# A change to a kernel

A Trainium2 kernel in raw Bass. Each change is traced through the code before it is run; then its result is given, and at the end why.

## The inputs

From the reference program:

~~~python
kernel_name = 'mk_conv_attn_hybrid_d2_conv_nhwc256_r4_432037'
~~~

The reference program's inputs, by name, type and shape:

~~~text
x: float32 [4, 16, 16, 64]
L0_conv_offset_w: float32 [3, 3, 64, 27]
L0_conv_offset_b: float32 [1, 1, 1, 27]
L0_conv_dcn_weight: float32 [64, 64, 3, 3]
L1_attn_w_qkv: float32 [768, 64]
L1_attn_w_out: float32 [64, 256]
L1_attn_b_out: float32 [64]
L1_attn_w1: float32 [256, 64]
L1_attn_wv: float32 [256, 64]
L1_attn_w2: float32 [64, 256]
L1_attn_ln1_g: float32 [64]
L1_attn_ln1_b: float32 [64]
L1_attn_ln2_g: float32 [64]
L1_attn_ln2_b: float32 [64]
L1_ffn_U_i: float32 [64, 64]
L1_ffn_V_i: float32 [64, 64]
L1_ffn_b_i: float32 [64]
L1_ffn_U_f: float32 [64, 64]
L1_ffn_V_f: float32 [64, 64]
L1_ffn_b_f: float32 [64]
L1_ffn_U_c: float32 [64, 64]
L1_ffn_V_c: float32 [64, 64]
L1_ffn_b_c: float32 [64]
L1_ffn_U_o: float32 [64, 64]
L1_ffn_V_o: float32 [64, 64]
L1_ffn_b_o: float32 [64]
~~~

## The kernel

This version passes the check below. Parts that the changes do not touch are left out, as marked.

~~~python
from contextlib import ExitStack
import numpy as np
import concourse.bass as bass
from concourse import mybir
F32 = mybir.dt.float32
BF16 = mybir.dt.bfloat16
ALU = mybir.AluOpType
ACT = mybir.ActivationFunctionType
AX = mybir.AxisListType
P = 128
B, SIDE, C = 4, 16, 64
N = SIDE * SIDE
TAPS = 9
OFFS = 3 * TAPS
OFFS2 = 2 * OFFS
ZC = TAPS * C // 2
HALVES = N // P
NHEADS, HD = 8, 32
HG = NHEADS * HD // P
HPG = NHEADS // HG
DFF = 256
FT = DFF // P
TT = 32
NT = N // TT
STEPS = TT
HC = C // 2
RING = 2 * STEPS
HATS_AT = 3
BATCH = 3
TOKENS_AT = (4, 7, 10)
CHANNELS_AT = (5, 8, 11)
KEYS_AT = (4, 7, 10)
VALUES_AT = (6, 9, 12)
SLOTS = 2 * BATCH
TURNS = 3
FIRST = -9
EXP_SHIFT = 20.0
HEADS = (11, 19)
FIRST_TILE_FROM = 18
PROJECT = 18
SUMMED = 21
WIDEN = 20
GELU = 20
PROJECTED = 19
GATED = 22
PRODUCT = 23
NARROW = 24
NARROWED = 26
STATS = (21, 26, 28)
AGGR = (22, 26, 29)
CENTRED = (24, 27)
SCALED = (25, 28, 30)
CELL_INPUT = 30
CELL_READY = 31
LEAD = 32
OUT_LAG = 2
GN_EPS = LN_EPS = 1e-5
COLS_LOAD = 4608
COLS_GROUPS = 4096
NS_STEP = 780
NS_FILL = 54
MOST = 3 * 512
COLS_EARLY = 512
NS_SCORES, NS_TURN, NS_WEIGH, NS_QUERIES = 570, 300, 320, 580
NS_PROJECT, NS_WIDEN, NS_NARROW, NS_INPUT, NS_PRELOAD, NS_STATES = 430, 545, 420, 140, 600, 210
K_ID, K_PAIR = 0, P
K_BASE = K_PAIR + P
K_GRID = K_BASE + HALVES * TAPS * 2
K_MASK = K_GRID + SIDE
K_END = K_MASK
CW_OW, CW_OB = 0, TAPS * OFFS2
CW_END = CW_OB + 1
AW_QKV, AW_OUT, AW_W1, AW_WV = 0, 768, 768 + HG * C, 768 + HG * C + DFF
AW_W2 = AW_WV + DFF
AW_BO = AW_W2 + FT * C
AW_END = AW_BO + 1
LW_V, LW_U, LW_END = 0, 3 * C, 6 * C
VEC_BO, VEC_G1, VEC_B1, VEC_G2, VEC_B2 = range(5)
def hybrid_kernel(nc, x_fm2, x_fm, conv_w, dcn_w, attn_w, lstm_w, vecs, consts, out):
    ctx = ExitStack()
    with ctx:
        def sb(name, shape, dt=F32):
            return ctx.enter_context(nc.sbuf_tensor(name, shape, dt))
        def bank(name):
            return ctx.enter_context(nc.psum_tensor(name, [P, 512], F32))
        def sem(name):
            return ctx.enter_context(nc.semaphore(name))
        X2 = sb("X2", [P, 2, N])
        X = sb("X", [C, B, N])
        CW = sb("CW", [P, CW_END])
        DW = sb("DW", [P, 2, TAPS * C])
        AW = sb("AW", [P, AW_END])
        LW = sb("LW", [C + 1, LW_END])
        VEC = sb("VEC", [P, 5, C])
        K = sb("K", [P, K_END])
        ident = K[:, K_ID:K_ID + P]
        pair = K[:, K_PAIR:K_PAIR + P]
        base = K[:, K_BASE:K_GRID].rearrange("p (h k d) -> p h k d", h=2, d=2)
        grid = K[:, K_GRID:K_GRID + SIDE]
        OW = CW[:, CW_OW:CW_OB].rearrange("p (t o) -> p t o", t=TAPS)
        OB = CW[0:OFFS2, CW_OB:CW_OB + 1]
        gstat = sb("gstat", [P, 2, 6])
        gmv = sb("gmv", [P, 2, 2])
        gsq = sb("gsq", [P, 2, 1])
        gme = sb("gme", [P, 2, 2])
        gvar = sb("gvar", [P, 2, 1])
        grs = sb("grs", [P, 2, 1])
        XN = sb("XN", [P, 2, SIDE + 2, SIDE + 2])
        XC = sb("XC", [P, 2, N])
        OM = sb("OM", [OFFS2, 2, N])
        POS = sb("POS", [P, 2, B, TAPS, HALVES])
        MK = sb("MK", [P, B, TAPS, HALVES])
        HAT = sb("HAT", [P, 2, B, TAPS, HALVES, SIDE])
        A = sb("A", [P, SLOTS, HALVES, N])
        AT = sb("AT", [P, SLOTS, 2, HALVES, P])
        Z = sb("Z", [P, 2, B, TAPS, C])
        T0F = sb("T0F", [C, B, N])
        T0 = sb("T0", [P, NT, C])
        st0 = sb("st0", [P, B, HALVES, 6])
        mv0 = sb("mv0", [P, B, HALVES, 2])
        rs0 = sb("rs0", [P, B, HALVES])
        T0T = sb("T0T", [P, B, HALVES, C])
        YT = sb("YT", [P, B, HALVES, 2, C])
        Y = sb("Y", [P, NT, C])
        YB = sb("YB", [P, NT, C])
        TB = sb("TB", [P, NT, C])
        YF = sb("YF", [P, B, N])
        KF = sb("KF", [P, HG, B, N])
        V = sb("V", [P, B, HALVES, NHEADS * HD])
        QS = sb("QS", [P, HG, B, TT])
        nmax = sb("nmax", [P, 2])
        rinv = sb("rinv", [P, 2])
        E = sb("E", [P, 2, N])
        ET = sb("ET", [P, 2, HALVES, P])
        O = sb("O", [P, HG, TT, B])
        AY = sb("AY", [P, P])
        R1 = sb("R1", [P, C])
        R2 = sb("R2", [P, C])
        X1 = sb("X1", [P, C])
        GE = sb("GE", [P, FT, P])
        FF = sb("FF", [P, FT, P])
        st = sb("st", [P, 3, 6])
        mv = sb("mv", [P, 3, 2])
        rs = sb("rs", [P, 3, 1])
        half_neg = sb("half_neg", [P, NT])
        T1 = sb("T1", [P, NT, C])
        LN3 = sb("LN3", [P, C])
        XT = sb("XT", [C + 1, NT, TT, B])
        VW = sb("VW", [P, 3, C])
        UW = sb("UW", [C + 1, 3, C])
        H = sb("H", [P, RING, B])
        SU = sb("SU", [C, B, 3])
        TO = sb("TO", [C, B])
        OUT = sb("OUT", [P, 2, C])
        FB = sb("FB", [P, 512], BF16)
        banks = [bank(f"bank{i}") for i in range(8)]
        b_misc, b_om, b_omt = banks[0], banks[1], banks[2]
        b_z = banks[3:8] + banks[0:1]
        b_at = banks[1:3] + banks[0:1]
        b_cv = banks[4:6]
        b_x, b_y, b_k = banks[3], banks[6], banks[7]
        b_c0, b_c1, b_cs, b_s0, b_s1, b_et, b_pv, b_t = banks
        b_cell = [b_c0, b_c1]
        b_s = [b_s0, b_s1]
        b_s_first = [b_s1, b_c1]
        b_et_first, b_pv_first = b_cs, b_c0
        CS = b_cs[C:P, 0:3 * B].rearrange("p (b q) -> p b q", q=3)
        TC = b_cs[C:P, 3 * B:4 * B]
        GT = b_cs[0:C, 0:3 * B].rearrange("p (b q) -> p b q", q=3)
        ld_x, ld_x1, ld_cw, ld_dw, ld_aw, ld_lw, ld_k, ld_v, zeroed, fb_zero, cs_zero = (sem(n) for n in (
            "ld_x", "ld_x1", "ld_cw", "ld_dw", "ld_aw", "ld_lw", "ld_k", "ld_v", "zeroed", "fb_zero", "cs_zero"))
        v_link = sem("v_link")
        p_link = sem("p_link")
        gn_sent, gn_avg, gn_var, gn_rs, xn_done, xc_done = (sem(n) for n in (
            "gn_sent", "gn_avg", "gn_var", "gn_rs", "xn_done", "xc_done"))
        om_mm, om_low, om_sb, omt_done, mask_act, dist, hat_abs, hat_act = (sem(n) for n in (
            "om_mm", "om_low", "om_sb", "omt_done", "mask_act", "dist", "hat_abs", "hat_act"))
# ... lines 178 to 197 left out
        GROUPS = [(b, k) for b in range(B) for k in range(TAPS)]
        UNITS = [(hg, b) for hg in range(HG) for b in range(B)]
        NU = len(UNITS)
        LAST = NT * STEPS
        def start(m):
            return m * STEPS - LEAD
        def at(g):
            return [(m, g - start(m)) for m in range(NT) if (FIRST if m else FIRST_TILE_FROM) <= g - start(m) < LEAD]
        def leaving(g):
            m, o = divmod(g - OUT_LAG, STEPS)
            return m - 1 if o == 0 and 1 <= m <= NT else None
        SCORES_AT = [-3] + [2 * u - 1 for u in range(1, NU)]
        EXP_AT = [2 * u for u in range(NU)]
        SUM_AT = [2 * u + 1 for u in range(NU)]
        TURN_AT = [2 * u + 2 for u in range(NU)]
        TURNED_AT = [2 * u + 3 for u in range(NU)]
        WEIGH_AT = [2 * u + 4 for u in range(NU)]
        def queries_at(m):
            return -6 if m == 1 else -9
        EVERY = range(start(0) + FIRST_TILE_FROM, LAST + OUT_LAG + 2)
        def unit(m, u):
            return UNITS[u] if m else (u % HG, u // HG)
        def score_bank(m, u):
            return (b_s if m else b_s_first)[u % 2]
        def sum_of(m, u):
            return score_bank(m, u)[:, N:N + 1]
        def queries_ready(m):
            return B + m
        def gate_out(m, gate, rows, cols):
            half, place = ((0, 0), (0, P), (C, 0))[gate]
            return b_cell[m % 2][half + rows.start:half + rows.stop, place + cols.start:place + cols.stop]
        @block.sync
        def _(sp):
            sp.dma_start(X2[:], x_fm2).then_inc(ld_x, 16)
            sp.dma_start(CW[:], conv_w).then_inc(ld_cw, 16)
            sp.dma_start(DW[:], dcn_w).then_inc(ld_dw, 16)
            sp.dma_start(AW[:], attn_w).then_inc(ld_aw, 16)
            sp.dma_start(VEC[:], vecs.rearrange("(o v) c -> o v c", o=1).to_broadcast([P, 5, C])).then_inc(ld_v, 16)
            for b in range(B):
                sp.wait_ge(t0_sb, b + 1)
                for q in range(P // TT):
                    sp.dma_start(T0[b:P:B, q::P // TT, :], T0T[TT * q:TT * (q + 1), b, :, :]).then_inc(t0_moved, 16)
                sp.wait_ge(y_done, b + 1)
                for q in range(P // TT):
                    sp.dma_start(Y[b:P:B, q::P // TT, :], YT[TT * q:TT * (q + 1), b, :, 0, :]).then_inc(y_moved, 16)
            for m in range(NT):
                sp.wait_ge(out_add, m + 1)
                if m >= 1:
                    sp.wait_ge(stored, 16 * m)
                sp.dma_start(out[m], OUT[:, m % 2, :]).then_inc(stored, 16)
            sp.wait_ge(stored, NT * 16)
        @block.gpsimd
        def _(pool):
            def link(ins, n=[0]):
                n[0] += 1
                ins.then_inc(p_link, 1)
                pool.wait_ge(p_link, n[0])
            nc.gpsimd.memset(XN[:], 0.0).then_inc(zeroed, 1)
            nc.gpsimd.memset(half_neg[:], -0.5).then_inc(zeroed, 1)
            nc.gpsimd.memset(H[:], 0.0).then_inc(zeroed, 1)
            nc.gpsimd.memset(VW[:], 0.0).then_inc(zeroed, 1)
            nc.gpsimd.memset(XT[:], 1.0).then_inc(zeroed, 1)
            nc.gpsimd.memset(SU[:], 1.0).then_inc(zeroed, 1)
            nc.gpsimd.memset(AY[:], 0.0).then_inc(zeroed, 1)
            pool.wait_ge(gn_var, 1)
            link(nc.gpsimd.tensor_scalar(gvar[:], gvar[:], GN_EPS, None, ALU.add))
            nc.gpsimd.tensor_tensor(grs[:, :, 0], gvar[:, :, 0], half_neg[:, 0:2], ALU.pow).then_inc(gn_rs, 1)
            pool.wait_ge(ld_lw, 16)
            for g, s in ((0, 0.5), (1, 1.0), (2, 0.5)):
                nc.gpsimd.tensor_scalar(VW[0:C, g, :], LW[0:C, LW_V + C * g:LW_V + C * (g + 1)], 0.5 * s, None,
                                        ALU.mult).then_inc(lw_done, 1)
                nc.gpsimd.tensor_scalar(UW[:, g, :], LW[:, LW_U + C * g:LW_U + C * (g + 1)], s, None,
                                        ALU.mult).then_inc(lw_done, 1)
            def first_root(b):
                pool.wait_ge(ln0_mv, b + 1)
                link(nc.gpsimd.tensor_scalar(rs0[:, b, :], mv0[:, b, :, 1], LN_EPS, None, ALU.add))
                nc.gpsimd.tensor_tensor(rs0[:, b, :], rs0[:, b, :], half_neg[:, 0:HALVES], ALU.pow).then_inc(ln0_rs, 1)
            def residuals():
                pool.wait_ge(ld_v, 16)
                pool.wait_ge(y_moved, 16 * B * P // TT)
                nc.gpsimd.tensor_tensor(YB[:], Y[:], VEC[:, VEC_BO:VEC_BO + 1, :].to_broadcast([P, NT, C]),
                                        ALU.add).then_inc(yb_done, 1)
                pool.wait_ge(t0_moved, 16 * B * P // TT)
                nc.gpsimd.tensor_tensor(TB[:], T0[:], VEC[:, VEC_B2:VEC_B2 + 1, :].to_broadcast([P, NT, C]),
                                        ALU.add).then_inc(yb_done, 1)
            def inverse_root(m, j):
                i = 3 * m + j + 1
                pool.wait_ge(t_mv, i)
                nc.gpsimd.tensor_scalar(rs[:, j, :], mv[:, j, 1:2], LN_EPS, None, ALU.add).then_inc(tp_link, 1)
                pool.wait_ge(tp_link, i)
                nc.gpsimd.tensor_tensor(rs[:, j, :], rs[:, j, :], half_neg[:, 0:1], ALU.pow).then_inc(t_rs, 1)
            def normalised(m, u):
                i = NU * m + u
                pool.wait_ge(e_inv, i + 1)
                nc.gpsimd.tensor_scalar(E[:, i % 2, :], E[:, i % 2, :], rinv[:, i % 2:i % 2 + 1], 1.0, ALU.mult, ALU.mult
                                        ).then_inc(e_norm, 1)
            for b in range(B - 1):
                first_root(b)
            normalised(0, 0)
            first_root(B - 1)
            for u in range(1, NU - 2):
                normalised(0, u)
            residuals()
            for g in EVERY:
                for m, o in at(g):
                    if m > 0 and o in SUM_AT:
                        normalised(m, SUM_AT.index(o))
                    if o in AGGR:
                        inverse_root(m, AGGR.index(o))
        @block.tensor
        def _(pe):
            def fill(cols, idle):
                while cols >= 128:
                    n = min(cols, 512)
                    nc.tensor.matmul(idle[:, 0:n], FB[:, 0:P], FB[:, 0:n], start=True, stop=True)
                    cols -= n
            pe.wait_ge(fb_zero, 1)
            fill(COLS_LOAD, banks[7])
            pe.wait_ge(ld_k, 16)
            pe.wait_ge(gn_sent, 2)
            nc.tensor.matmul(b_misc[:, 0:4], pair, gme[:].rearrange("p j s -> p (j s)"),
                             start=True, stop=True).then_inc(gn_avg, 1)
            fill(COLS_GROUPS, banks[7])
            pe.wait_ge(ld_cw, 16)
            pe.wait_ge(xn_done, 2)
            for t in range(TAPS):
                dy, dx = t // 3, t % 3
                r = slice(C * (t % 2), C * (t % 2) + OFFS2)
                mm = nc.tensor.matmul(b_om[r, :].rearrange("p (j y x) -> p j y x", j=2, y=SIDE), OW[:, t, :],
                                      XN[:, :, dy:dy + SIDE, dx:dx + SIDE], start=(t < 2), stop=(t >= TAPS - 2))
            mm.then_inc(om_mm, 1)
            def z(i):
                b, pt = divmod(i, 2)
                if i >= 3:
                    pe.wait_ge(z_sb, 2 * (i - 2))
                for m in range(2):
                    nc.tensor.matmul(b_z[2 * (i % 3) + m][:, 0:ZC],
                                     XC[:, b // 2, P * pt:P * (pt + 1)], DW[:, b % 2, ZC * m:ZC * (m + 1)],
                                     start=True, stop=True).then_inc(z_mm, 1)
            pe.wait_ge(ld_dw, 16)
            pe.wait_ge(xc_done, 2)
            z(0)
            for i in range(4):
                j, h = divmod(i, 2)
                if h == 0:
                    pe.wait_ge(om_sb, j + 1)
                mm = nc.tensor.transpose(b_omt[:, OFFS2 * i:OFFS2 * (i + 1)], OM[:, j, P * h:P * (h + 1)],
                                         ident[0:OFFS2, 0:OFFS2])
            mm.then_inc(omt_done, 1)
            for i in range(1, 2 * B):
                z(i)
            def turn(g):
                pe.wait_ge(a_done, g + 1)
                if g == 0:
                    pe.wait_ge(dist, 1)
                if g == 2:
                    pe.wait_ge(z_sb, 4 * B)
                elif g >= TURNS:
                    pe.wait_ge(at_sb, g - TURNS + 1)
                for pt in range(2):
                    for h in range(HALVES):
                        q = 2 * pt + h
                        mm = nc.tensor.transpose(b_at[g % TURNS][:, P * q:P * (q + 1)],
                                                 A[:, g % SLOTS, h, P * pt:P * (pt + 1)], ident)
                mm.then_inc(at_mm, 1)
            def gather(g):
                b, k = GROUPS[g]
                pe.wait_ge(at_sb, g + 1)
                if k == 0 and b >= 2:
                    pe.wait_ge(t0f_done, 2 * (b - 1))
                for pt in range(2):
                    mm = nc.tensor.matmul(b_cv[b % 2][C * pt:C * (pt + 1), 0:N], Z[:, pt, b, k, :],
                                          AT[:, g % SLOTS, pt, :, :], start=(k == 0), stop=(k == TAPS - 1))
                mm.then_inc(cv_mm, 1)
            def tokens(b):
                pe.wait_ge(t0f_done, 2 * (b + 1))
                if b == 0:
                    pe.wait_ge(z_sb, 4 * B)
                else:
                    pe.wait_ge(yf_done, b)
                for h in range(HALVES):
                    mm = nc.tensor.transpose(b_x[:, C * h:C * (h + 1)], T0F[:, b, P * h:P * (h + 1)], ident[0:C, 0:C])
                mm.then_inc(t0_mm, 1)
            def channels(b):
                pe.wait_ge(y_done, b + 1)
                for h in range(HALVES):
                    mm = nc.tensor.transpose(b_x[:, P * h:P * (h + 1)], YT[:, b, h, :, :].rearrange("p d c -> p (d c)"),
                                             ident)
                mm.then_inc(yt_mm, 1)
            def keys_queries(b):
# ... lines 388 to 393 left out
                for hg in range(HG):
                    r = slice(C * hg, C * (hg + 1))
                    nc.tensor.matmul((b_y, b_k)[hg][:, 0:N], AW[r, AW_QKV + 256 + P * hg:AW_QKV + 256 + P * (hg + 1)],
                                     YF[r, b, :], start=True, stop=True).then_inc(k_mm, 1)
                for hg in range(HG):
                    r = slice(C * hg, C * (hg + 1))
                    mm = nc.tensor.matmul((b_y, b_k)[hg][:, N:N + TT], AW[r, AW_QKV + P * hg:AW_QKV + P * (hg + 1)],
                                          YF[r, b, 0:TT], start=True, stop=True)
                mm.then_inc(q_mm, 1)
            def values(b):
                pe.wait_ge(k_sb, 2 * (b + 1))
                pe.wait_ge(q_done, b + 1)
                for h in range(HALVES):
                    r = slice(C * h, C * (h + 1))
                    mm = nc.tensor.matmul((b_y, b_k)[h][:, 0:256], YF[r, b, P * h:P * (h + 1)],
                                          AW[r, AW_QKV + 512:AW_QKV + 768], start=True, stop=True)
                mm.then_inc(v_mm, 1)
            def queries(m):
                pe.wait_ge(et_sb, NU * m)
                pe.wait_ge(r_done, 2 * m - 1)
                for hg in range(HG):
                    mm = nc.tensor.matmul(b_et[:, P * hg:P * (hg + 1)], AW[0:C, AW_QKV + P * hg:AW_QKV + P * (hg + 1)],
                                          YF[0:C, :, TT * m:TT * (m + 1)], start=True, stop=True)
                mm.then_inc(q_mm, 1)
            def scores(m, u):
# ... lines 419 to 431 left out
                for h in range(HPG):
                    r = slice(HD * h, HD * (h + 1))
                    mm = nc.tensor.matmul(score_bank(m, u)[r, 0:N], QS[r, hg, b, :], KF[r, hg, b, :], start=True, stop=True)
                mm.then_inc(s_mm, 1)
            def turn_probs(m, u):
# ... lines 437 to 445 left out
                for h in range(HALVES):
                    mm = nc.tensor.transpose((b_et if m else b_et_first)[:, P * h:P * (h + 1)],
                                             E[:, i % 2, P * h:P * (h + 1)], ident)
                mm.then_inc(et_mm, 1)
            def weigh(m, u):
# ... lines 451 to 459 left out
                for half in range(HALVES):
                    for h in range(HPG):
                        r = slice(HD * h, HD * (h + 1))
                        c = slice(P * hg + HD * h, P * hg + HD * (h + 1))
                        mm = nc.tensor.matmul((b_pv if m else b_pv_first)[r, P * hg + TT * b:P * hg + TT * (b + 1)],
                                              V[:, b, half, c], ET[:, i % 2, half, TT * h:TT * (h + 1)],
                                              start=(half == 0), stop=(half == HALVES - 1), skip_group_check=True)
                mm.then_inc(pv_mm, 1)
            for j in range(len(GROUPS) // BATCH + 1):
# ... lines 469 to 513 left out
            def project_turned(m, hg):
                pe.wait_ge(o_done, HG * m + hg + 1)
                if hg == 0 and m >= 1:
                    pe.wait_ge(xt_done, m)
                if hg == 0 and m >= 2:
                    pe.wait_ge(out_add, m - 1)
                mm = nc.tensor.matmul(b_t[0:C, 0:P], AW[:, AW_OUT + C * hg:AW_OUT + C * (hg + 1)],
                                      O[:, hg, :, :].rearrange("p t b -> p (t b)"), start=(hg == 0), stop=(hg == HG - 1),
                                      skip_group_check=True)
                if hg == HG - 1:
                    mm.then_inc(yf_mm, 1)
            def project(m, hg):
                pe.wait_ge(o_done, HG * m + hg + 1)
                mm = nc.tensor.matmul(b_et[:, 0:C], O[:, hg, :, :].rearrange("p t b -> p (t b)"),
                                      AW[:, AW_OUT + C * hg:AW_OUT + C * (hg + 1)], start=(hg == 0), stop=(hg == HG - 1),
                                      skip_group_check=True)
                if hg == HG - 1:
                    mm.then_inc(y_mm, 1)
            def widen(m, part):
                dst = (b_t, b_pv)[part]
                pe.wait_ge(ay_done, m + 1)
                for j in range(FT):
                    w = AW_W1 + P * (FT * part + j)
                    mm = nc.tensor.matmul(dst[:, P * j:P * (j + 1)], AW[:, w:w + P], AY[:], start=True, stop=True)
                mm.then_inc(h_mm, 1)
            def narrow(m):
                pe.wait_ge(ff_done, m + 1)
                for j in range(FT):
                    mm = nc.tensor.matmul(b_t[:, 0:C], FF[:, j, :], AW[:, AW_W2 + C * j:AW_W2 + C * (j + 1)],
                                          start=(j == 0), stop=(j == FT - 1))
                mm.then_inc(ff_mm, 1)
            def turn_input(m):
                pe.wait_ge(ln3_done, m + 1)
                nc.tensor.transpose(b_t[0:C, 0:P], LN3[:], ident).then_inc(xt_mm, 1)
            def turn_states(m):
                pe.wait_ge(h_done, STEPS * (m + 1))
                pe.wait_ge(xt_done, min(m + 2, NT))
                r = slice(STEPS * (m % 2), STEPS * (m % 2) + STEPS)
                nc.tensor.transpose(b_t[:, 0:C], H[0:C, r, :].rearrange("p s b -> p (s b)"), ident[0:C, 0:C]
                                    ).then_inc(out_mm, 1)
            def preload(m):
                pe.wait_ge(xt_done, m + 1)
                if m >= 2:
                    pe.wait_ge(gates, STEPS * (m - 1))
                    pe.wait_ge(o_gate, STEPS * (m - 1))
                else:
                    pe.wait_ge(lw_done, 6)
                    pe.wait_ge(zeroed, 7)
                for gate in range(3):
                    nc.tensor.matmul(gate_out(m, gate, slice(0, C), slice(0, P)), UW[:, gate, :],
                                     XT[:, m, :, :].rearrange("p s b -> p (s b)"), start=(gate != 1), stop=True,
                                     skip_group_check=True)
            def planned(g):
                ns = 0
                for m, o in at(g):
                    ns += NS_QUERIES * (o == queries_at(m)) + NS_SCORES * (o in SCORES_AT) + NS_WEIGH * (o in WEIGH_AT)
                    ns += NS_TURN * (o in TURN_AT) + NS_PROJECT * (o in (PROJECT, PROJECT + 1)) + NS_PROJECT // 2 * (o == PROJECT + 2)
                    ns += NS_WIDEN * (o in (WIDEN, WIDEN + 1)) + NS_NARROW * (o == NARROW)
                    ns += NS_INPUT * (o == CELL_INPUT) + NS_PRELOAD * (o == CELL_READY)
                return ns + NS_STATES * (leaving(g) is not None)
            def beside(g):
                for m, o in at(g):
# ... lines 576 to 598 left out
                    if o == NARROW:
                        narrow(m)
                if leaving(g) is not None:
                    turn_states(leaving(g))
            def gate_sums(m, s, gate):
                for r in (slice(0, HC), slice(HC, C)):
                    mm = nc.tensor.matmul(gate_out(m, gate, r, slice(B * s, B * (s + 1))), VW[0:C, gate, r],
                                          H[0:C, (STEPS * m + s - 1) % RING, :], start=False, stop=True,
                                          skip_group_check=True)
                return mm
            for g in EVERY:
# ... lines 610 to 625 left out
        def _(act):
# ... lines 627 to 630 left out
            act.wait_ge(gn_rs, 1)
            act.wait_ge(xn_done, 2)
            for j in range(2):
                nc.scalar.copy(XC[:, j, :].rearrange("p (y x) -> p y x", y=SIDE), XN[:, j, 1:SIDE + 1, 1:SIDE + 1]
                               ).then_inc(xc_done, 1)
            def z_out(i):
                b, pt = divmod(i, 2)
                for m in range(2):
                    act.wait_ge(z_mm, 2 * i + m + 1)
                    nc.scalar.copy(Z[:, pt, b, :, :].rearrange("p k f -> p (k f)")[:, ZC * m:ZC * (m + 1)],
                                   b_z[2 * (i % 3) + m][:, 0:ZC]).then_inc(z_sb, 1)
# ... lines 642 to 651 left out
            def hats_abs(b):
                v = HAT[:, :, b, :, :, :].rearrange("p d k h v -> p d (k h v)")
                act.wait_ge(dist, b + 1)
                nc.scalar.activation(v, v, ACT.Abs).then_inc(hat_abs, 1)
            def hats_relu(b):
                v = HAT[:, :, b, :, :, :].rearrange("p d k h v -> p d (k h v)")
                act.wait_ge(hat_abs, b + 1)
                nc.scalar.activation(v, v, ACT.Relu, bias=1.0, scale=-1.0).then_inc(hat_act, 1)
# ... lines 660 to 665 left out
            def tokens_out(b):
                act.wait_ge(t0_mm, b + 1)
                act.wait_ge(ln0_st, b + 1)
                nc.scalar.copy(T0T[:, b, :, :].rearrange("p h c -> p (h c)"), b_x[:, 0:P]).then_inc(t0_sb, 1)
            def channels_out(b):
                act.wait_ge(yt_mm, b + 1)
                nc.scalar.copy(YF[:, b, :], b_x[:, 0:N]).then_inc(yf_done, 1)
            def keys_out(b):
                for hg in range(HG):
                    act.wait_ge(k_mm, 2 * b + hg + 1)
                    if hg == 0:
                        act.wait_ge(q_done, b + 1)
                    nc.scalar.copy(KF[:, hg, b, :], (b_y, b_k)[hg][:, 0:N]).then_inc(k_sb, 1)
            def values_out(b):
                act.wait_ge(v_mm, b + 1)
                for h in range(HALVES):
                    nc.scalar.copy(V[:, b, h, :], (b_y, b_k)[h][:, 0:256]).then_inc(v_sb, 1)
            def exponents(m, u):
                i = NU * m + u
                act.wait_ge(s_max, i + 1)
                if i >= 2:
                    act.wait_ge(et_mm, i - 1)
                nc.scalar.activation(E[:, i % 2, :], score_bank(m, u)[:, 0:N], ACT.Sigmoid, bias=nmax[:, i % 2:i % 2 + 1],
                                     accum_out=sum_of(m, u)).then_inc(e_done, 1)
            def turned(m, u):
                i = NU * m + u
                act.wait_ge(et_mm, i + 1)
                if i >= 2:
                    act.wait_ge(pv_mm, i - 1)
                nc.scalar.copy(ET[:, i % 2, :, :].rearrange("p h q -> p (h q)"), (b_et if m else b_et_first)[:, 0:N]
                               ).then_inc(et_sb, 1)
# ... lines 697 to 724 left out
            exponents(0, 3)
            turned(0, 2)
            keys_out(3)
            exponents(0, 4)
            values_out(3)
            turned(0, 3)
            exponents(0, 5)
            turned(0, 4)
            exponents(0, 6)
            turned(0, 5)
            exponents(0, 7)
            turned(0, 6)
            turned(0, 7)
            def queries_out(m):
                act.wait_ge(q_mm, B + m)
                act.wait_ge(s_mm, NU * m)
                nc.scalar.mul(QS[:].rearrange("p g b t -> p (g b t)"), b_et[:, 0:2 * P], HD ** -0.5).then_inc(q_done, 1)
            def gelu(m):
                act.wait_ge(h_mm, 2 * m + 1)
                ge = GE[:].rearrange("p j q -> p (j q)")
                nc.scalar.activation(ge, b_t[:, 0:FT * P], ACT.Erf, scale=2 ** -0.5).then_inc(ge_done, 1)
            act.wait_ge(zeroed, 7)
            for g in EVERY:
                if 0 <= g < LAST:
                    m, s = divmod(g, STEPS)
                    act.wait_ge(ig_mm, g + 1)
                    nc.scalar.activation(GT[:, :, 1:3].rearrange("p b g -> p g b"),
                                         b_cell[m % 2][0:C, 0:2 * P].rearrange("p (g s b) -> p g s b", g=2, b=B)[:, :, s, :],
                                         ACT.Tanh).then_inc(gates, 1)
                    act.wait_ge(o_mm, g + 1)
                    nc.scalar.activation(TO[:], gate_out(m, 2, slice(0, C), slice(B * s, B * (s + 1))), ACT.Tanh
                                         ).then_inc(o_gate, 1)
                    act.wait_ge(cell, g + 1)
                    nc.scalar.activation(TC, CS[:, :, 2], ACT.Tanh, scale=0.5).then_inc(tanh_c, 1)
                for m, o in at(g):
                    if m > 0 and o == queries_at(m) + 1:
                        queries_out(m)
                    if m > 0 and o in EXP_AT:
                        exponents(m, EXP_AT.index(o))
                    if m > 0 and o in TURNED_AT:
                        turned(m, TURNED_AT.index(o))
                    if o == PROJECTED:
                        act.wait_ge(yf_mm, m + 1)
                        nc.scalar.activation(AY[0:C, :], b_t[0:C, 0:P], ACT.Identity, bias=AW[0:C, AW_BO:AW_BO + 1]
                                             ).then_inc(ay_done, 1)
                    if o == GELU:
                        gelu(m)
        @block.vector
        def _(dve):
            def link(ins, n=[0]):
                n[0] += 1
                ins.then_inc(v_link, 1)
                dve.wait_ge(v_link, n[0])
            nc.vector.memset(FB[:], 0.0).then_inc(fb_zero, 1)
            dve.wait_ge(ld_x, 16)
            for j in range(2):
                ins = nc.vector.bn_stats(gstat[:, j, :], X2[:, j, :])
            link(ins)
            for j in range(2):
                ins = nc.vector.bn_aggr(gmv[:, j, :], gstat[:, j, :])
            link(ins)
            nc.vector.tensor_copy(gme[:, :, 0:1], gmv[:, :, 0:1]).then_inc(gn_sent, 1)
            link(nc.vector.tensor_tensor(gsq[:], gmv[:, :, 0:1], gmv[:, :, 0:1], ALU.mult))
            nc.vector.tensor_tensor(gme[:, :, 1:2], gsq[:], gmv[:, :, 1:2], ALU.add).then_inc(gn_sent, 1)
            dve.wait_ge(gn_avg, 1)
            link(nc.vector.tensor_copy(gmv[:].rearrange("p j s -> p (j s)"), b_misc[:, 0:4]))
            link(nc.vector.tensor_tensor(gsq[:], gmv[:, :, 0:1], gmv[:, :, 0:1], ALU.mult))
            nc.vector.tensor_tensor(gvar[:], gmv[:, :, 1:2], gsq[:], ALU.subtract).then_inc(gn_var, 1)
            dve.wait_ge(zeroed, 7)
            dve.wait_ge(gn_rs, 1)
            for j in range(2):
                nc.vector.tensor_scalar(XN[:, j, 1:SIDE + 1, 1:SIDE + 1],
                                        X2[:, j, :].rearrange("p (y x) -> p y x", y=SIDE),
                                        gmv[:, j, 0:1], grs[:, j, :], ALU.subtract, ALU.mult).then_inc(xn_done, 1)
            for j in range(2):
                dve.wait_ge(om_low, j + 1)
                nc.vector.tensor_tensor(OM[:, j, :], b_om[C:C + OFFS2, N * j:N * (j + 1)], OM[:, j, :], ALU.add
                                        ).then_inc(om_sb, 1)
            dve.wait_ge(ld_k, 16)
            dve.wait_ge(omt_done, 1)
            dve.wait_ge(mask_act, 4)
            for i in range(4):
                j, h = divmod(i, 2)
                src = b_omt[:, OFFS2 * i:OFFS2 * (i + 1)].rearrange("p (b o) -> p b o", b=2)[:, :, 0:18].rearrange(
                    "p b (k d) -> p b k d", d=2)
                for bb in range(2):
                    ins = nc.vector.tensor_tensor(POS[:, :, 2 * j + bb, :, h].rearrange("p d k -> p k d"),
                                                  src[:, bb], base[:, h], ALU.add)
            link(ins)
            pos = POS[:].rearrange("p d b k h -> p (d b k h)")
            nc.vector.tensor_scalar(MK[:], MK[:], 0.5, 0.5, ALU.mult, ALU.add)
            link(nc.vector.tensor_scalar(pos, pos, 0.0, float(SIDE + 1), ALU.max, ALU.min))
            def distances(b):
                kh = TAPS * HALVES
                p_b = POS[:, :, b, :, :].rearrange("p d k h -> p d (k h)")
                nc.vector.tensor_tensor(HAT[:, :, b, :, :, :].rearrange("p d k h v -> p d (k h) v"),
                                        p_b[:, :, :, None].to_broadcast([P, 2, kh, SIDE]),
                                        grid[:, None, None, :].to_broadcast([P, 2, kh, SIDE]),
                                        ALU.subtract).then_inc(dist, 1)
            def masked(b):
                dve.wait_ge(hat_act, b + 1)
                v = HAT[:, 0, b, :, :, :].rearrange("p k h v -> p (k h) v")
                m = MK[:, b, :, :].rearrange("p k h -> p (k h)")
                link(nc.vector.tensor_tensor(v, v, m[:, :, None].to_broadcast([P, TAPS * HALVES, SIDE]), ALU.mult))
            def sampled(b):
                dve.wait_ge(cv_mm, TAPS * (b + 1))
                if b == 0:
                    dve.wait_ge(ld_x1, 16)
                low, high = (b_cv[b % 2][C * i:C * (i + 1), 0:N] for i in range(2))
                nc.vector.tensor_tensor(T0F[:, b, :], low, X[:, b, :], ALU.add).then_inc(t0f_done, 1)
                dve.wait_ge(t0f_done, 2 * b + 1)
                nc.vector.tensor_tensor(T0F[:, b, :], high, T0F[:, b, :], ALU.add).then_inc(t0f_done, 1)
            def token_stats(b):
                dve.wait_ge(t0_mm, b + 1)
                for h in range(HALVES):
                    ins = nc.vector.bn_stats(st0[:, b, h, :], b_x[:, C * h:C * (h + 1)])
                ins.then_inc(ln0_st, 1)
                dve.wait_ge(ln0_st, b + 1)
                for h in range(HALVES):
                    ins = nc.vector.bn_aggr(mv0[:, b, h, :], st0[:, b, h, :])
                ins.then_inc(ln0_mv, 1)
            def token_norm(b):
                dve.wait_ge(ln0_rs, b + 1)
                dve.wait_ge(t0_sb, b + 1)
                for h in range(HALVES):
                    ins = nc.vector.tensor_scalar(YT[:, b, h, :, :], T0T[:, b, h, None, :].to_broadcast([P, 2, C]),
                                                  mv0[:, b, h, 0:1], rs0[:, b, h:h + 1], ALU.subtract, ALU.mult)
                ins.then_inc(y_done, 1)
            def first_queries(b):
                dve.wait_ge(q_mm, b + 1)
                for hg in range(HG):
                    ins = nc.vector.tensor_scalar(QS[:, hg, b, :], (b_y, b_k)[hg][:, N:N + TT], HD ** -0.5, None, ALU.mult)
                ins.then_inc(q_done, 1)
            def largest(m, u):
                i = NU * m + u
                dve.wait_ge(s_mm, i + 1)
                nc.vector.tensor_reduce(nmax[:, i % 2:i % 2 + 1], score_bank(m, u)[:, 0:N], AX.X, ALU.max, negate=True
                                        ).then_inc(s_neg, 1)
            def shifted(m, u):
                i = NU * m + u
                dve.wait_ge(s_neg, i + 1)
                nc.vector.tensor_scalar(nmax[:, i % 2:i % 2 + 1], nmax[:, i % 2:i % 2 + 1], EXP_SHIFT, None, ALU.subtract
                                        ).then_inc(s_max, 1)
            def inverse_sum(m, u):
                i = NU * m + u
                dve.wait_ge(e_done, i + 1)
                if i >= 2:
                    dve.wait_ge(e_norm, i - 1 - (0 if m == 0 else 2))
                nc.vector.reciprocal(rinv[:, i % 2:i % 2 + 1], sum_of(m, u)).then_inc(e_inv, 1)
            def normalised(u):
                dve.wait_ge(e_inv, u + 1)
                nc.vector.tensor_scalar(E[:, u % 2, :], E[:, u % 2, :], rinv[:, u % 2:u % 2 + 1], None, ALU.mult
                                        ).then_inc(e_first, 1)
            distances(0)
            distances(1)
            for g, (b, k) in enumerate(GROUPS):
# ... lines 881 to 887 left out
                nc.vector.tensor_tensor(A[:, g % SLOTS, :, :].rearrange("p h (y x) -> p h y x", y=SIDE),
                                        HAT[:, 0, b, k, :, :, None].to_broadcast(sh),
                                        HAT[:, 1, b, k, :, None, :].to_broadcast(sh), ALU.mult).then_inc(a_done, 1)
                j, last = divmod(g, BATCH)
                if last == BATCH - 1 and j in TOKENS_AT:
# ... lines 893 to 931 left out
            def heads_out(m, hg):
                dve.wait_ge(pv_mm, NU * m + B * (hg + 1) if m else NU)
                if m >= 1:
                    dve.wait_ge(y_mm, m)
                nc.vector.tensor_copy(O[:, hg, :, :].rearrange("p t b -> p b t"),
                                      (b_pv if m else b_pv_first)[:, P * hg:P * (hg + 1)].rearrange("p (b t) -> p b t", b=B)).then_inc(o_done, 1)
            def norm_stats(m, j, src):
                nc.vector.bn_stats(st[:, j, :], src).then_inc(st_done, 1)
            def norm_aggr(m, j):
                dve.wait_ge(st_done, 3 * m + j + 1)
                nc.vector.bn_aggr(mv[:, j, :], st[:, j, :]).then_inc(t_mv, 1)
            def norm_apply(m, j, dst, src):
                dve.wait_ge(t_rs, 3 * m + j + 1)
                return nc.vector.tensor_scalar(dst, src, mv[:, j, 0:1], rs[:, j, :], ALU.subtract, ALU.mult)
            def centre(m, j, r, gain):
                dve.wait_ge(t_mv, 3 * m + j + 1)
                nc.vector.scalar_tensor_tensor(out=r, in0=r, scalar=mv[:, j, 0:1], in1=VEC[:, gain, :],
                                               op0=ALU.subtract, op1=ALU.mult).then_inc(centred, 1)
            def scale(m, j, dst, r, bias):
                dve.wait_ge(centred, 2 * m + j + 1)
                dve.wait_ge(t_rs, 3 * m + j + 1)
                return nc.vector.scalar_tensor_tensor(out=dst, in0=r, scalar=rs[:, j, :], in1=bias,
                                                      op0=ALU.mult, op1=ALU.add)
            def beside_gates(g):
                for m, o in at(g):
# ... lines 957 to 966 left out
                    if o == SUMMED:
                        dve.wait_ge(y_mm, m + 1)
                        if m == 0:
                            dve.wait_ge(yb_done, 1)
                        nc.vector.tensor_tensor(R1[:], b_et[:, 0:C], YB[:, m, :], ALU.add).then_inc(r_done, 1)
                    if m == 0 and o == AGGR[0]:
                        norm_aggr(m, 0)
                    if o == GATED:
                        ge = GE[:].rearrange("p j q -> p (j q)")
                        dve.wait_ge(ge_done, m + 1)
                        nc.vector.scalar_tensor_tensor(out=ge, in0=ge, scalar=1.0, in1=b_t[:, 0:FT * P],
                                                       op0=ALU.add, op1=ALU.mult).then_inc(gated, 1)
                    if o == CENTRED[0]:
                        centre(m, 0, R1[:], VEC_G1)
                    if o == SCALED[0]:
                        scale(m, 0, X1[:], R1[:], VEC[:, VEC_B1, :]).then_inc(x1_done, 1)
                    if o == PRODUCT:
                        dve.wait_ge(gated, m + 1)
                        dve.wait_ge(h_mm, 2 * m + 2)
                        nc.vector.tensor_tensor(FF[:].rearrange("p j q -> p (j q)"), b_pv[:, 0:FT * P],
                                                GE[:].rearrange("p j q -> p (j q)"), ALU.mult).then_inc(ff_done, 1)
                    if o == NARROWED:
                        dve.wait_ge(ff_mm, m + 1)
                        dve.wait_ge(x1_done, m + 1)
                        nc.vector.scalar_tensor_tensor(out=R2[:], in0=b_t[:, 0:C], scalar=0.5, in1=X1[:],
                                                       op0=ALU.mult, op1=ALU.add).then_inc(r_done, 1)
                    if o == STATS[1]:
                        dve.wait_ge(r_done, 2 * m + 2)
# ... lines 995 to 1005 left out
                    if o == CELL_READY:
                        dve.wait_ge(xt_mm, m + 1)
                        nc.vector.tensor_copy(XT[0:C, m, :, :].rearrange("p t b -> p (t b)"), b_t[0:C, 0:P]
                                              ).then_inc(xt_done, 1)
                if leaving(g - 1) is not None:
                    m = leaving(g - 1)
                    dve.wait_ge(out_mm, m + 1)
                    if m >= 2:
                        dve.wait_ge(stored, 16 * (m - 1))
                    nc.vector.scalar_tensor_tensor(out=OUT[:, m % 2, :], in0=b_t[:, 0:C], scalar=0.5, in1=T1[:, m, :],
                                                   op0=ALU.mult, op1=ALU.add).then_inc(out_add, 1)
            def beside_tanh(g):
                for m, o in at(g):
# ... lines 1019 to 1032 left out
            for g in EVERY:
                cell_step = 0 <= g < LAST
                if cell_step:
# ... lines 1036 to 1039 left out
                    nc.vector.scalar_tensor_tensor(out=SU[:, :, 2], in0=H[0:C, (g - 1) % RING, :], scalar=0.5,
                                                   in1=CS[:, :, 2], op0=ALU.mult, op1=ALU.mult).then_inc(u_done, 1)
                beside_gates(g)
                if cell_step:
                    dve.wait_ge(gates, g + 1)
                    dve.wait_ge(u_done, g + 1)
                    nc.vector.tensor_tensor_scan(CS.rearrange("p b q -> p (b q)"),
                                                 GT.rearrange("p b q -> p (b q)"),
                                                 SU[:].rearrange("p b q -> p (b q)"), 0.0,
                                                 op0=ALU.mult, op1=ALU.add).then_inc(cell, 1)
                beside_tanh(g)
                if cell_step:
# ... lines 1052 to 1055 left out
                    nc.vector.scalar_tensor_tensor(out=H[0:C, g % RING, :], in0=TO[:], scalar=1.0, in1=TC,
                                                   op0=ALU.add, op1=ALU.mult).then_inc(h_done, 1)
def shape_constants():
    k = np.zeros((P, K_END), np.float32)
    p = np.arange(P)
    k[p, K_ID + p] = 1.0
    k[:, K_PAIR:K_PAIR + P] = np.where(p[:, None] // 2 == p[None, :] // 2, 0.5, 0.0)
    base = np.zeros((P, HALVES, TAPS, 2), np.float32)
    for h in range(HALVES):
# ... lines 1065 to 1105 left out
def kernel(**inputs):
    import concourse.bacc as _bacc
    from concourse.bass_utils import run_bass_kernel_spmd as _run
    nc = _bacc.Bacc("TRN2", target_bir_lowering=False, num_devices=1)
    arrays = packed(inputs)
    args = [nc.dram_tensor(f"in_{n}", a.shape, F32, kind="ExternalInput").ap() for n, a in arrays.items()]
    out = nc.dram_tensor("out_0_dram", (NT, P, C), F32, kind="ExternalOutput").ap()
    hybrid_kernel(nc, *args, out)
    r = _run(nc, [{f"in_{n}": a for n, a in arrays.items()}], core_ids=[0])
    tiles = r.results[0]["out_0_dram"].reshape(NT, TT, B, C)
    return tiles.transpose(2, 0, 1, 3).reshape(B, SIDE, SIDE, C)
~~~

## The check

Each version is built for the chip and then run in the instruction-level simulator with its race detector on. The run must end, and the outputs must be finite and agree with the reference within bounds. A version can fail by a data race, a semaphore race, a deadlock, NaN or inf, wrong values, a read of memory that it has not written, or a refusal by the build. The simulator fills memory that was never written with NaN and refuses most reads of bytes that still belong to an earlier tile. The race detector takes semaphore waits and drains, with what follows from them, as order. Queue order serves between TensorE's matmuls and transposes, except in the row-tile case below; on another engine it does not order a compute instruction's write after an earlier compute instruction's read, whatever the distance. It also counts as data races, when nothing orders them, two engines on one PSUM bank and 32-partition quadrant, reads included; two matmuls from different row tiles of one tiling mode into one bank and quadrant; and two Pool instructions in which different Q7 cores both read or both write the same 16 partitions, the cores being counted from each operand's start partition. A wait on an engine's compute instruction covers its earlier compute instructions. Most reads of SBUF or PSUM bytes last written under another tensor's name are refused, padding included.

## Change 1, to the kernel above

~~~diff
--- before.py
+++ after.py
@@ -102,7 +102,8 @@
         gstat = sb("gstat", [P, 2, 6])
         gmv = sb("gmv", [P, 2, 2])
         gsq = sb("gsq", [P, 2, 1])
-        gme = sb("gme", [P, 2, 2])
+        gneg = sb("gneg", [P, 2])
+        gavg = sb("gavg", [P, 2])
         gvar = sb("gvar", [P, 2, 1])
         grs = sb("grs", [P, 2, 1])
         XN = sb("XN", [P, 2, SIDE + 2, SIDE + 2])
@@ -260,7 +261,6 @@
             nc.gpsimd.memset(SU[:], 1.0).then_inc(zeroed, 1)
             nc.gpsimd.memset(AY[:], 0.0).then_inc(zeroed, 1)
             pool.wait_ge(gn_var, 1)
-            link(nc.gpsimd.tensor_scalar(gvar[:], gvar[:], GN_EPS, None, ALU.add))
             nc.gpsimd.tensor_tensor(grs[:, :, 0], gvar[:, :, 0], half_neg[:, 0:2], ALU.pow).then_inc(gn_rs, 1)
             pool.wait_ge(ld_lw, 16)
             for g, s in ((0, 0.5), (1, 1.0), (2, 0.5)):
@@ -314,9 +314,11 @@
             pe.wait_ge(fb_zero, 1)
             fill(COLS_LOAD, banks[7])
             pe.wait_ge(ld_k, 16)
+            pe.wait_ge(gn_sent, 1)
+            nc.tensor.matmul(b_misc[:, 0:2], pair, gmv[:, :, 0], start=True, stop=True)
+            nc.tensor.matmul(b_misc[:, 2:4], pair, gmv[:, :, 1], start=True, stop=False)
             pe.wait_ge(gn_sent, 2)
-            nc.tensor.matmul(b_misc[:, 0:4], pair, gme[:].rearrange("p j s -> p (j s)"),
-                             start=True, stop=True).then_inc(gn_avg, 1)
+            nc.tensor.matmul(b_misc[:, 2:4], pair, gsq[:, :, 0], start=False, stop=True).then_inc(gn_avg, 1)
             fill(COLS_GROUPS, banks[7])
             pe.wait_ge(ld_cw, 16)
             pe.wait_ge(xn_done, 2)
@@ -782,20 +784,24 @@
             link(ins)
             for j in range(2):
                 ins = nc.vector.bn_aggr(gmv[:, j, :], gstat[:, j, :])
-            link(ins)
-            nc.vector.tensor_copy(gme[:, :, 0:1], gmv[:, :, 0:1]).then_inc(gn_sent, 1)
-            link(nc.vector.tensor_tensor(gsq[:], gmv[:, :, 0:1], gmv[:, :, 0:1], ALU.mult))
-            nc.vector.tensor_tensor(gme[:, :, 1:2], gsq[:], gmv[:, :, 1:2], ALU.add).then_inc(gn_sent, 1)
+            ins.then_inc(gn_sent, 1)
+            dve.wait_ge(gn_sent, 1)
+            for j in range(2):
+                ins = nc.vector.tensor_scalar(gsq[:, j, :], gmv[:, j, 0:1], gmv[:, j, 0:1], GN_EPS, ALU.mult, ALU.add)
+            ins.then_inc(gn_sent, 1)
             dve.wait_ge(gn_avg, 1)
-            link(nc.vector.tensor_copy(gmv[:].rearrange("p j s -> p (j s)"), b_misc[:, 0:4]))
-            link(nc.vector.tensor_tensor(gsq[:], gmv[:, :, 0:1], gmv[:, :, 0:1], ALU.mult))
-            nc.vector.tensor_tensor(gvar[:], gmv[:, :, 1:2], gsq[:], ALU.subtract).then_inc(gn_var, 1)
+            nc.vector.tensor_scalar(gneg[:], b_misc[:, 0:2], -1.0, None, ALU.mult)
+            link(nc.vector.tensor_copy(gavg[:], b_misc[:, 0:2]))
+            for j in range(2):
+                ins = nc.vector.scalar_tensor_tensor(out=gvar[:, j, :], in0=gneg[:, j:j + 1], scalar=gavg[:, j:j + 1],
+                                                     in1=b_misc[:, 2 + j:3 + j], op0=ALU.mult, op1=ALU.add)
+            ins.then_inc(gn_var, 1)
             dve.wait_ge(zeroed, 7)
             dve.wait_ge(gn_rs, 1)
             for j in range(2):
                 nc.vector.tensor_scalar(XN[:, j, 1:SIDE + 1, 1:SIDE + 1],
                                         X2[:, j, :].rearrange("p (y x) -> p y x", y=SIDE),
-                                        gmv[:, j, 0:1], grs[:, j, :], ALU.subtract, ALU.mult).then_inc(xn_done, 1)
+                                        gneg[:, j:j + 1], grs[:, j, :], ALU.add, ALU.mult).then_inc(xn_done, 1)
             for j in range(2):
                 dve.wait_ge(om_low, j + 1)
                 nc.vector.tensor_tensor(OM[:, j, :], b_om[C:C + OFFS2, N * j:N * (j + 1)], OM[:, j, :], ALU.add
~~~

### Trace

1. The diff, hunk by hunk.
- Hunk 1: SBUF tensor `gme` [P,2,2] goes; `gneg` [P,2] and `gavg` [P,2] come in.
- Hunk 2 (Pool): the `link(...)` that added `GN_EPS` to `gvar` goes, with its `p_link` increment and wait.
- Hunk 3 (TensorE): one matmul into `b_misc[:, 0:4]` (bank 0) becomes three, reading `gmv[:, :, 0]`, `gmv[:, :, 1]` and `gsq[:, :, 0]`, behind `gn_sent` 1 and 2; the last increments `gn_avg`.
- Hunk 4 (VectorE): `gn_sent` now comes from `bn_aggr` and from the `gsq` ops; `gneg`, `gavg` and `gvar` are made from `b_misc`; `v_link` loses two uses; `gmv` is no longer overwritten.
- Hunk 5 (VectorE): `XN` uses `gneg` with add in place of `gmv` with subtract.

2. Semaphore counts. `gn_sent` had two increments and still has two: the second `bn_aggr` (1), the second `gsq` op (2). Can the wait for 1 be met by the other increment? The `gsq` ops stand behind `dve.wait_ge(gn_sent, 1)`, so value 1 always comes from `bn_aggr`. TensorE waits for 1, then 2; each value has one source. `gn_avg` and `gn_var` keep one increment each. `link` counts itself through `n`, so removing calls leaves the `v_link` values consistent. No cycle: TensorE waits on VectorE for `gn_sent`, VectorE then waits for `gn_avg`, Pool for `gn_var`.

3. `gmv` and `gsq`. Writers of `gmv`: the two `bn_aggr`, the wait on the second covering the first. Readers: the `gsq` ops behind `dve.wait_ge(gn_sent, 1)`, and matmuls 1 and 2 behind `pe.wait_ge(gn_sent, 1)`. The old later write `tensor_copy(gmv...)` is gone, so no printed write follows these reads. `gsq[:, 0, :]` and `gsq[:, 1, :]` are written by disjoint ops and read by matmul 3 behind `pe.wait_ge(gn_sent, 2)`. The old second write of `gsq` is gone too. Both tensors are written under their own names before the first read.

4. Operands of the matmuls. `gmv[:, :, 0]` is [128, 2] with step 2 fp32 elements, `gsq[:, :, 0]` is [128, 2] with step 1; `pair` is [128, 128] fp32, loaded behind `ld_k`. Outputs are [128, 2] fp32 in PSUM. The passing code streams a strided moving operand from `XN`, but that settles little alone; the Trainium skill, "SBUF — State Buffer", states that dims after the first are element steps along the partition, and step 2 stays inside the 4-element row.

5. Written-bits in bank 0. Matmul 1, start, clears the bits of the bank on all four quadrants and writes columns 0:2. Matmul 2, start, clears the bits again and writes columns 2:4. Does it destroy columns 0:2? The Trainium skill, "PSUM — Partial Sum Buffer", states that a first matmul clears bits and not data, that unwritten bytes stay readable, and that matmuls complete in program order. Group 1 is closed by `stop=True` before group 2 opens, and nothing accumulates onto 0:2 afterwards. Matmul 3, without start, finds bits set on 2:4 by matmul 2 and adds. Only a sequencer wait lies between 2 and 3; `fill(COLS_GROUPS, banks[7])` comes after and targets bank 7. Only one group is open at a time, so the warning about two open groups in one bank does not apply, and the group check has a start, then a stop, on the same columns.

6. VectorE reads of bank 0. All four reads (`gneg`, `gavg`, two `scalar_tensor_tensor`) stand behind `dve.wait_ge(gn_avg, 1)`, which is on matmul 3 and covers 1 and 2. The last read now is the second `gvar` op, which increments `gn_var`. Next TensorE write to bank 0: `b_z = banks[3:8] + banks[0:1]`, so `b_z[5]`, first at `z(2)` with m=1 (2·2+1 = 5). It follows `pe.wait_ge(xn_done, 2)`, and the `XN` ops come later on VectorE than the `gvar` ops; a wait on them covers the earlier ones. `b_at[2]` and `b_c0` in bank 0 are later still. No other engine touches bank 0 in this window in the printed lines.

7. New names. `gneg` is written without its own increment. Is its read ordered? The next instruction is `link(nc.vector.tensor_copy(gavg[:], ...))`, and the wait on it covers the earlier `gneg` write. So `in0=gneg[:, j:j + 1]`, `scalar=gavg[:, j:j + 1]` and the later use of `gneg` in `XN` are all behind that link. The `scalar_tensor_tensor` has one PSUM tensor input (`in1`), the limit that the PSUM page gives; `in0` and the scalar start at partition 0 in SBUF. The same form with `in1=b_t[...]` is the gated step. Shapes: out [128,1], `in1` columns 2 (j=0) and 3 (j=1). In `XN` both pointer scalars are fp32.

8. Pool after the removed link. The sequence is seven memsets, `pool.wait_ge(gn_var, 1)`, then the pow reading `gvar` and `half_neg`, writing `grs`. `gvar` is covered by `gn_var`. `half_neg` was written by Pool's own second memset. The removed link's wait covered Pool's earlier instructions, that memset among them. What orders the memset before the pow now? `gn_var` comes from VectorE, and its chain is `ld_x`, `v_link`, `gn_sent`, `gn_avg`. `gn_avg` comes from TensorE behind `fb_zero`, `ld_k`, `gn_sent`. `dve.wait_ge(zeroed, 7)` stands after the `gn_var` increment, not before it. TensorE's `pe.wait_ge(zeroed, 7)` is in `preload`, far later. Pool itself has no wait on `zeroed`. `ld_x` comes from the first Sync DMA with no wait; `ld_k` is not issued in the printed lines, and ScalarE lines 627 to 630 are left out. So in the printed lines no semaphore chain links the `half_neg` memset to the pow.

9. Does Pool's queue order serve? The check grants queue order between TensorE instructions only. The Trainium skill, "GPSIMD Engine Reference", states that consecutive Pool instructions are no barrier between cores. Both accesses start at partition 0, so each core reads what it wrote, and the cross-core clause is not hit. But the passing code guards same-core read after write on Pool with a wait each time (`link` in `first_root`, `tp_link` in `inverse_root`), and here the write of `half_neg` and its read have neither wait nor drain between them. The read-after-write is unordered on every schedule.

10. Values. With m, v per channel: columns 0:2 hold avg(m); columns 2:4 hold avg(v) + avg(m² + eps), and `pair` rows sum 0.5+0.5, so eps passes once. `gvar` = −avg(m)·avg(m) + that = group variance + eps, as before. `XN` = (x + (−mean))·rs. The arithmetic matches. Later `half_neg` reads in `first_root` sit behind a link.

11. Weighing. Semaphores, PSUM groups, new tensors and values close. The one open item is the pow reading `half_neg[:, 0:2]` with nothing ordering it after `memset(half_neg[:], -0.5)`, since the only wait that did so left with the removed `link`. In time the memset is long finished, so values would be right; the detector is expected to report a data race on `half_neg` at that pow. The doubt is whether it accepts same-core queue order for a read after a write on Pool.

Verdict before the run: it fails with a data race (chance of passing: 30 in 100).

### Result

The version failed with a data race.

~~~text
RaceCondition: Single-core race (core 0)
READ(half_neg) without proper synchronization with prior op WRITE(half_neg) which is Pool instruction #6, but this READ is only synchronized with Pool instructions through #4.
Prior Instruction I-124 :  PL Memset out=[dt.float32@half_neg_set:[[8, 128], [1, 8]]] mode=Const constant=3204448256  update:S[zeroed]++1
Current Instruction I-131 :  PL TensorTensor wait:S[gn_var]>=1 out=[dt.float32@grs_set:[[2, 128], [1, 2]]] in=[dt.float32@gvar_set:[[2, 128], [1, 2]], dt.float32@half_neg_set:[[8, 128], [1, 2]]] op=AluOpType.pow  update:S[gn_rs]++1
~~~

## Trying a fix

Steps 8, 9 and 11 found this. Pool instruction #6 is I-124, the `half_neg` memset that increments `zeroed`; I-131, the pow, waits only for `gn_var` and is ordered after Pool through #4. The repair supplies a Pool wait: `zeroed` at 7 covers every memset.

~~~diff
--- before.py
+++ after.py
@@ -261,4 +261,5 @@
             nc.gpsimd.memset(SU[:], 1.0).then_inc(zeroed, 1)
             nc.gpsimd.memset(AY[:], 0.0).then_inc(zeroed, 1)
+            pool.wait_ge(zeroed, 7)
             pool.wait_ge(gn_var, 1)
             nc.gpsimd.tensor_tensor(grs[:, :, 0], gvar[:, :, 0], half_neg[:, 0:2], ALU.pow).then_inc(gn_rs, 1)
~~~

All seven memsets precede the new wait and each increments `zeroed` once, so 7 is reached without any other engine and no cycle arises. The pow then follows the `half_neg` memset. No count and no space changes, and epsilon still enters through `gsq`. The remaining risk is a second fault hidden behind this one, in the three matmuls into `b_misc` or the new `gneg` and `gavg` reads; the trace closed both, so passing is likely. Chance of passing: 88 in 100.

The patched version passed the check.

The run confirms that the wait on `zeroed` closes the race and that the patched version has no further fault that the check reports; it was not run on a chip. The patch cures the fault. The pow also waits for the `XT`, `SU` and `AY` memsets, as behind the old `link`. A wait for 4 in the same place would cover `half_neg` and `VW` (not run). The Pool add of `GN_EPS` stays removed.

## Why change 1 failed

The rule comes from the message: for the race detector, queue order on Pool does not order a read after the same engine's write, even with five memsets between them. Before the change, the `p_link` wait of the removed `link` protected the pow.

Harm on a chip is not settled. Here both operands start at partition 0, so each core reads its own write, and nothing shown says that this case fails (not run).

The trace in hindsight. Step 8 decided it.

Step 1 is false in "`v_link` loses two uses": four `link` calls go and one comes, a net loss of three. Step 7 is loose in "The same form": the operands lie in the same memories, but the gated step has the immediate `scalar=1.0`, while the new op has the pointer scalar `gavg[:, j:j + 1]`.

Step 8 could not see the left-out ScalarE lines for `ld_k`; the message shows that no chain through them reaches the memset. Step 9 is false in "neither wait nor drain between them": `pool.wait_ge(gn_var, 1)` stands between the two, but it does not cover the memset. Step 9 rested on the passing code's habit, and the result settles step 11's doubt: same-core queue order is not accepted. "Long finished" in step 11 was a guess.

The trace missed the `VW` memset, which the same `link` covered before Pool's later writes to `VW`. That second pair was likely left open too; the patched version orders it, but no run tested it alone.

To carry over. When a change removes an instruction that carried a wait on its own engine, list every earlier read and write on that engine that the wait covered, start-up memsets included. Outside TensorE, where queue order serves except between different row tiles of one tiling mode in one bank and quadrant, find another wait, direct or through another engine, or a drain. It must stand before each later read or overwrite of the bytes written, and before each overwrite of the bytes read.
